# A change to a kernel

A Trainium2 kernel in raw Bass. Each change is traced through the code before it is run; then its result is given, and at the end why.

## The inputs

The reference program's inputs, by name, type and shape:

~~~text
x: float32 [64, 128, 512]
ctx_2048: float32 [64, 128, 512]
L0_attn_Wq: float32 [512, 512]
L0_attn_bq: float32 [512]
L0_attn_Wk: float32 [512, 512]
L0_attn_bk: float32 [512]
L0_attn_Wv: float32 [512, 512]
L0_attn_bv: float32 [512]
L0_attn_Wo: float32 [512, 512]
L0_attn_bo: float32 [512]
L0_xattn_Wi: float32 [1536, 16]
L0_xattn_bi: float32 [16]
L0_xattn_Wf: float32 [1536, 16]
L0_xattn_bf: float32 [16]
L0_xattn_ln_scale: float32 [512]
L0_ffn_select_weight: float32 [8, 512, 8]
L0_ffn_select_mean_diff: float32 [8, 512]
L0_ffn_imp_center: float32 [8]
L0_ffn_imp_slope: float32 [8]
L0_ffn_lora_update: float32 [8, 512, 8]
L0_ffn_lora_degen: float32 [8, 512, 8]
L0_ffn_bias_w: float32 [8, 512]
L0_ffn_debias_w: float32 [8, 512]
~~~

## The kernel

This version passes the check below. Parts that the changes do not touch are left out, as marked.

~~~python
from collections import namedtuple
from contextlib import ExitStack
import concourse.bass as bass
from concourse import mybir
ALU = mybir.AluOpType
ACT = mybir.ActivationFunctionType
AX_X = mybir.AxisListType.X
F32 = mybir.dt.float32
F32R = mybir.dt.float32r
BF16 = mybir.dt.bfloat16
P = 128
NT = 64
E = 512
CH = E // P
H = 16
D = E // H
HD = D + 1
G = 16
GW = 32 + H
NX = 8
NR = 8
NW = 2 * NX * NR + NX
NL = NX * NR + NX
LN_EPS = 1e-5
ML_EPS = 1e-6
LAGS = 6
PADS = 7
PEEL = 10
class Tile:
    def __init__(self, k, regs=None, dma=None, u=None):
        self.k, self.regs, self.dma, self.u = k, regs, dma, u
    def older(self, n):
        return Tile(self.k - n, self.regs, self.dma, self.u)
    def parity(self):
        return self.k % 2
    def real(self):
        return self.regs is not None or 0 <= self.k < NT
    def index(self):
        return self.k if self.u is None else self.u * 2 + self.k
def upto(tile, back=0):
    if tile.regs is None:
        return min(max(tile.k + 1 - back, 0), NT)
    return tile.regs[tile.k + 1 - back]
def upto_quarter(tile, j):
    if tile.regs is None:
        return 4 * tile.k + j + 1
    return tile.regs[("quarter", 4 * tile.k + j + 1)]
def landed(tile, pieces):
    if tile.dma is None:
        return 16 * pieces * (tile.k // 2 + 1)
    return tile.dma[(pieces, tile.k // 2 + 1)]
def stored(tile):
    return 16 * tile.k if tile.dma is None else tile.dma[("out", tile.k)]
def bass_decoder(nc, x, ctx, wq, wk, wv, wo, bqkv, bo, rope, ident, mask_l, mask_r, head_rows,
                 w_gate, b_gate, ln_scale, w_expert, debias, degen, expert_rows, out):
    with ExitStack() as stack:
        def sb(name, shape, dt=F32):
            return stack.enter_context(nc.sbuf_tensor(name, shape, dt))
        def sem(name):
            return stack.enter_context(nc.semaphore(name))
# ... lines 61 to 79 left out
        degen_sb = sb("degen_sb", [NL, E])
# ... lines 81 to 87 left out
        QT = sb("QT", [P, E])
        KT = sb("KT", [P, E])
        VT = sb("VT", [P, E])
        VG = sb("VG", [P, CH, P])
        neg_max = sb("neg_max", [P, 4, 4])
        ex = sb("ex", [P, 4, 4, 32])
        PT = sb("PT", [P, 4, 4, 32])
# ... lines 95 to 116 left out
        FM = sb("FM", [H, P])
# ... lines 118 to 121 left out
        m_dram = nc.dram_tensor("m_rows", (2, H, P), F32, kind="Internal").ap()
# ... lines 123 to 135 left out
        rs2 = sb("rs2", [P, 1])
        x2 = [sb(f"x2_{i}", [P, E]) for i in range(2)]
        rs2sq = sb("rs2sq", [P, 1])
        x2sq = [sb(f"x2sq{i}", [P, 1]) for i in range(2)]
# ... lines 140 to 146 left out
        f_s = sb("f_s", [P, NX])
        f_u = sb("f_u", [P, NX])
        f_v = sb("f_v", [P, NX])
        f_e = sb("f_e", [P, NX])
        f_e1 = sb("f_e1", [P, NX])
        gate = sb("gate", [P, NX])
        g_max = sb("g_max", [P, 1])
        g_key = sb("g_key", [P, NX])
        g_kmax = sb("g_kmax", [P, 1])
        g_rest = [sb(f"g_rest{i}", [P, 1]) for i in range(2)]
        L = sb("L", [P, NL])
        LT = sb("LT", [NL, P])
        y3 = [sb(f"y3_{i}", [P, E]) for i in range(2)]
        st3 = sb("st3", [P, 6])
        mv3 = sb("mv3", [P, 2])
        ve3 = sb("ve3", [P, 1])
        rs3 = sb("rs3", [P, 1])
        yo = sb("yo", [P, E])
        quad = stack.enter_context(nc.psum_tensor("quad", [P, 4, 512], F32))
        bank = {i: stack.enter_context(nc.psum_tensor(f"bank{i}", [P, 512], F32)) for i in range(4, 8)}
        once = """const_in w_in bias_step prod_set shift_ps scale_set
            shift_set pads_set high_set low_set center_set""".split()
        each = """xT_ps xhigh_sb xlow_sb q_ps k_ps v_ps QT_sb KT_sb VT_sb VG_ps VG_sb xres_sb
            S_ps max_sb sub_sb ex_sb sum_sb rec_sb exn_sb PT_sb
            O_ps Ohigh_sb Olow_sb proj_ps r1_sb st1_sb mv1_sb ve1_sb rs1_sb x1_sb
            x1T_ps x1T_sb cT_ps cT_sb c1_ps c1_sb gate_ps gs_sb gabs_sb gexp_sb gln_sb logf_sb
            Fs_sb a_sb M_sb FM_sb aT_ps acol_sb QK_ps H_ps Hs_sb sq_sb
            hn0_sb hn1_sb hn2_sb hnn_sb hvar_sb hve_sb hrs_sb y1_sb y2_sb r2_sb
            st2_sb mv2_sb ve2_sb rs2_sb x2_sb rs2sq_sb
            x2T_ps x2T_sb F_ps fz_sb fz2_sb fn1_sb fn2_sb fn3_sb fs_sb fu_sb fv_sb fe_sb fe1_sb
            gate_sb gmax_sb gkey_sb gkmax_sb oh_sb L_sb LT_ps LT_sb Y_ps y3_sb st3_sb mv3_sb
            ve3_sb rs3_sb yo_sb""".split()
        four = "Dx_sb Dm_sb C_sb".split()
        two = "x_in c_in r_in mb_in".split()
        semaphores = {n: sem(n) for n in once + each + ["y_out", "m_out"]}
        semaphores |= {n: [sem(f"{n}{j}") for j in range(4)] for n in four}
        semaphores |= {n: [sem(f"{n}{j}") for j in range(2)] for n in two}
        s = namedtuple("Semaphores", semaphores)(**semaphores)
        w_in = [[Dx[0][:, i].rearrange("p c n -> p (c n)") for i in range(CH)],
                [Dx[1][:, i].rearrange("p c n -> p (c n)") for i in range(CH)],
                [Mb[0][:, 4 * c:4 * c + 4, :].rearrange("p g n -> p (g n)") for c in range(CH)],
                [Mb[1][:, 4 * c:4 * c + 4, :].rearrange("p g n -> p (g n)") for c in range(CH)]]
        bias_in = [t[0:1, :] for t in (y3[0], y3[1], yo)]
        bias_rest = [t[0:1, :] for t in (x1[0], x1[1], x2[0])]
        consts = [
            *[(bias_in[n], bqkv[:, n * E:(n + 1) * E]) for n in range(3)], (bo_sb[:], bo.broadcast_to([P, E])), (id_sb[:], ident),
            (wg_sb[:], w_gate.rearrange("(m c p) n -> p m c n", p=P, c=CH)), (bg_sb[:], b_gate),
            (lns_sb[:], ln_scale.broadcast_to([P, E])), (wx_sb[:], w_expert.rearrange("(c p) n -> p c n", p=P)),
            (debias_sb[:], debias.rearrange("(c p) n -> p c n", p=P)), (degen_sb[:], degen),
            (xrow_sb[:], expert_rows.unsqueeze(0).broadcast_to([P, 3, NX])),
        ]
        CONST_IN = 16 * len(consts)
        def flat(t):
            return t[:].rearrange("p w v n -> p (w v n)")
        def chunks(t):
            return t[:].rearrange("p c n -> p (c n)")
        def edge(eng, t, *pairs):
            if t.regs is None:
                for semaphore, back in pairs:
                    eng.wait_ge(semaphore, upto(t, back))
        def steps(eng, step, stop=NT):
            for k in range(PEEL):
                step(Tile(k))
            with eng.Fori(PEEL // 2, stop // 2) as u:
                regs = {k: eng.snap(u * 2 + k) for k in range(-LAGS - 2, 3)}
                dma = {(n, k): eng.snap(u * (16 * n) + 16 * n * k) for n in (1, 4) for k in range(-1, 2)}
                dma |= {("out", k): eng.snap(u * 32 + 16 * k) for k in range(-LAGS, 2)}
                for k in range(2):
                    step(Tile(k, regs, dma, u))
            for k in range(stop, NT + LAGS):
                step(Tile(k))
# ... lines 218 to 220 left out
        def _(sp):
            for dst, src in consts:
                sp.dma_start(dst, src).then_inc(s.const_in, 16)
            def load_x(t):
                for w in range(4):
                    rows = xb[t.parity()][32 * w:32 * w + 32, :]
                    sp.dma_start(rows, x_v[t.index(), w]).then_inc(
                        s.x_in[t.parity()], 16)
            def load_res(t):
                sp.dma_start(xr[t.parity()][:], x[t.index()]).then_inc(s.r_in[t.parity()], 16)
            def load_ctx(t):
                sp.dma_start(cb[t.parity()][:], ctx[t.index()]).then_inc(s.c_in[t.parity()], 16)
            def store(t):
                sp.wait_ge(s.yo_sb, upto(t))
                sp.dma_start(out[t.index()], yo[:]).then_inc(s.y_out, 16)
            def spread_M(t):
                sp.wait_ge(s.M_sb, upto(t))
                edge(sp, t, (s.Dx_sb[3], 2))
                sp.dma_start(m_dram[t.parity()], M_row[:]).then_inc(s.m_out, 16)
                sp.wait_ge(s.m_out, stored(t.older(-1)))
                sp.dma_start(Mb[t.parity()][:], m_dram[t.parity()].unsqueeze(0).broadcast_to([P, H, P])).then_inc(
                    s.mb_in[t.parity()], 16)
# ... lines 243 to 249 left out
            def step(a):
# ... lines 251 to 254 left out
                if n1.real():
                    sp.wait_ge(s.cT_ps, upto(n1, 2))
                    load_ctx(n1)
                    sp.wait_ge(s.r1_sb, upto(n1, 2))
                    load_res(n1)
                if f.real():
# ... lines 261 to 266 left out
        def _(pe):
            mm = nc.tensor.matmul
            def transposes(dst, src):
                for c in range(CH):
                    last = nc.tensor.transpose(dst[:, c * P:(c + 1) * P], src[:, c * P:(c + 1) * P], id_sb[:])
                return last
            def bias(b, n):
                mm(bank[b][:], ones_bf[:], bias3[:, n * E:(n + 1) * E], start=True, stop=False)
            def product(b, high, low, n, first):
                for c in range(CH):
                    mm(bank[b][:], high[:, c, :], w_high[n][:, c, :], start=first and c == 0, stop=False)
                    mm(bank[b][:], high[:, c, :], w_low[n][:, c, :], start=False, stop=False)
                for c in range(CH):
                    last = mm(bank[b][:], low[:, c, :], w_high[n][:, c, :], start=False, stop=c == CH - 1)
                return last
            def p_xT(t):
                pe.wait_ge(s.x_in[t.parity()], landed(t, 4))
                edge(pe, t, (s.cT_sb, 1), (s.r1_sb, 2), (s.x1T_sb, 2))
                transposes(bank[5], xb[t.parity()]).then_inc(s.xT_ps, 1)
            def p_q(t):
                if t.k == 0 and t.regs is None:
                    pe.wait_ge(s.low_set, 4)
                pe.wait_ge(s.xlow_sb, upto(t))
                edge(pe, t, (s.xhigh_sb, 0), (s.VT_sb, 1), (s.VG_sb, 1), (s.fn1_sb, 5))
                bias(4, 0)
                product(4, x_high, x_low, 0, False).then_inc(s.q_ps, 1)
            def p_k(t):
                pe.wait_ge(s.x2T_sb, upto(t, 4))
                edge(pe, t, (s.xhigh_sb, 0), (s.xlow_sb, 0), (s.Hs_sb, 3), (s.acol_sb, 2), (s.y3_sb, 6), (s.LT_sb, 6))
                bias(6, 1)
                product(6, x_high, x_low, 1, False).then_inc(s.k_ps, 1)
            def p_v(t):
                edge(pe, t, (s.xhigh_sb, 0), (s.xlow_sb, 0), (s.VG_sb, 1), (s.QT_sb, 0), (s.fn1_sb, 4))
                bias(4, 2)
                product(4, x_high, x_low, 2, False).then_inc(s.v_ps, 1)
            def p_VG(t):
                pe.wait_ge(s.VT_sb, upto(t))
                edge(pe, t, (s.QT_sb, 0), (s.fn1_sb, 4))
                transposes(bank[4], VT).then_inc(s.VG_ps, 1)
            def a_S(t):
                for j in range(4):
                    pe.wait_ge(s.C_sb[j], upto(t, 2))
                edge(pe, t, (s.QT_sb, 0), (s.KT_sb, 0), (s.Ohigh_sb, 1), (s.Olow_sb, 1))
                for w in range(4):
                    mm(quad[:, w, 0:P], pair_l[:], pair_r[:], start=True, stop=True, skip_group_check=True)
                for v in range(4):
                    for c in range(4):
                        cols = slice(v * P + 32 * c, v * P + 32 * c + 32)
                        for w in range(4):
                            rows = slice(32 * w, 32 * w + 32)
                            last = mm(quad[32 * c:32 * c + 32, w, 32 * v:32 * v + 32], QT[rows, cols], KT[rows, cols],
                                      start=False, stop=True, skip_group_check=True, tile_position=(32 * w, 32 * c))
                last.then_inc(s.S_ps, 1)
            def a_O(t):
                pe.wait_ge(s.pads_set, PADS)
                pe.wait_ge(s.PT_sb, upto(t))
                pe.wait_ge(s.VG_sb, upto(t))
                edge(pe, t, (s.sub_sb, 0), *[(s.C_sb[j], 2) for j in range(4)])
                for v in range(4):
                    for w in range(4):
                        for c in range(4):
                            rows = slice(32 * c, 32 * c + 32)
                            last = mm(quad[32 * w:32 * w + 32, c, 32 * v:32 * v + 32], VG[rows, v, 32 * w:32 * w + 32],
                                      PT[rows, w, v, :], start=True, stop=True, skip_group_check=True,
                                      tile_position=(32 * c, 32 * w))
                last.then_inc(s.O_ps, 1)
            def a_proj(t):
                pe.wait_ge(s.Olow_sb, upto(t))
                edge(pe, t, (s.Ohigh_sb, 0), (s.cT_sb, 0), (s.xlow_sb, -1), (s.x1T_sb, 1))
                high = O_high[:].rearrange("p (c n) -> p c n", n=P)
                low = O_low[:].rearrange("p (c n) -> p c n", n=P)
                product(5, high, low, 3, True).then_inc(s.proj_ps, 1)
            def m_cT(t):
                pe.wait_ge(s.c_in[t.parity()], landed(t, 1))
                edge(pe, t, (s.xlow_sb, 0), (s.r1_sb, 1), (s.x1T_sb, 1))
                transposes(bank[5], cb[t.parity()]).then_inc(s.cT_ps, 1)
            def m_c1(t):
                edge(pe, t, (s.cT_sb, 0), (s.gs_sb, 0), (s.Hs_sb, 1))
                for c in range(CH):
                    last = mm(bank[7][:, c * P:(c + 1) * P], cT[t.parity()][:, c, :], center[:], start=True, stop=True)
                last.then_inc(s.c1_ps, 1)
            def m_x1T(t):
                pe.wait_ge(s.x1_sb, upto(t))
                edge(pe, t, (s.cT_sb, 0), (s.xlow_sb, -1), (s.r1_sb, 0))
                transposes(bank[5], x1[t.parity()]).then_inc(s.x1T_ps, 1)
            def m_gate(t):
                pe.wait_ge(s.x1T_sb, upto(t))
                edge(pe, t, (s.cT_sb, 0), (s.c1_sb, 1), (s.Hs_sb, 2))
                for n in range(CH):
                    mm(bank[7][0:GW, 0:P], wg_sb[:, 0, n, :], x1T[t.parity()][:, n, :], start=(n == 0), stop=False)
                for n in range(CH):
                    last = mm(bank[7][0:GW, 0:P], wg_ctx[:, n, :], cT[t.parity()][:, n, :], start=False,
                              stop=(n == CH - 1))
                last.then_inc(s.gate_ps, 1)
            def m_aT(t):
                pe.wait_ge(s.pads_set, PADS)
                pe.wait_ge(s.FM_sb, upto(t))
                pe.wait_ge(s.Hs_sb, upto(t, 1))
                edge(pe, t, (s.y3_sb, 5), (s.x2T_sb, 3), (s.KT_sb, -1), (s.LT_sb, 4))
                nc.tensor.transpose(bank[6][:, 0:H], a_row[:], id_sb[0:H, 0:H])
                nc.tensor.transpose(bank[6][:, H:2 * H], FM[:], id_sb[0:H, 0:H]).then_inc(s.aT_ps, 1)
            def m_QK(t):
                for j in range(3):
                    pe.wait_ge(s.Dm_sb[j], upto(t))
                edge(pe, t, (s.x1T_sb, 0), (s.cT_sb, 0), (s.sub_sb, -1), (s.Ohigh_sb, -1), (s.Olow_sb, -1))
                for n in range(CH):
                    for j in range(4):
                        rows = slice(32 * j, 32 * j + 32)
                        last = mm(quad[:, j, n * P:(n + 1) * P], cT[t.parity()][rows, n, :], x1T[t.parity()][rows, n, :],
                                  start=True, stop=True)
                last.then_inc(s.QK_ps, 1)
            def m_H(t):
                pe.wait_ge(s.LT_sb, upto(t, 3))
                for j in range(4):
                    pe.wait_ge(s.C_sb[j], upto(t))
                edge(pe, t, (s.c1_sb, 0), (s.acol_sb, 0), (s.y3_sb, 4), (s.x2T_sb, 2), (s.KT_sb, -2), (s.gs_sb, -1))
                for h in range(H):
                    last = mm(bank[6 + h // 8][:, (h % 8) * HD:(h % 8 + 1) * HD], Dx[t.parity()][:, h % 4, h // 4, :],
                              c1[:, h, :], start=True, stop=True)
                last.then_inc(s.H_ps, 1)
            def x_x2T(t):
                pe.wait_ge(s.x2_sb, upto(t))
                edge(pe, t, (s.Hs_sb, -1), (s.acol_sb, -2), (s.y3_sb, 2), (s.KT_sb, -3), (s.LT_sb, 2))
                transposes(bank[6], x2[t.parity()]).then_inc(s.x2T_ps, 1)
            def x_F(t):
                pe.wait_ge(s.x2T_sb, upto(t))
                pe.wait_ge(s.QT_sb, upto(t, -4))
                edge(pe, t, (s.VT_sb, -3), (s.VG_sb, -3))
                for c in range(CH):
                    last = mm(bank[4][:, 0:NW], x2T[:, c, :], wx_sb[:, c, :], start=(c == 0), stop=(c == CH - 1))
                last.then_inc(s.F_ps, 1)
            def x_LT(t):
                pe.wait_ge(s.L_sb, upto(t))
                pe.wait_ge(s.KT_sb, upto(t, -5))
                edge(pe, t, (s.Hs_sb, -2), (s.acol_sb, -3), (s.y3_sb, 1), (s.x2T_sb, -1))
                nc.tensor.transpose(bank[6][0:NL, 0:P], L[:], id_sb[:]).then_inc(s.LT_ps, 1)
            def x_Y(t):
                pe.wait_ge(s.acol_sb, upto(t, -4))
                edge(pe, t, (s.LT_sb, 0), (s.Hs_sb, -3), (s.x2T_sb, -1), (s.KT_sb, -5))
                mm(bank[6][:], LT[:], degen_sb[:], start=True, stop=True).then_inc(s.Y_ps, 1)
            pe.wait_ge(s.const_in, CONST_IN)
            pe.wait_ge(s.prod_set, 3)
            pe.wait_ge(s.pads_set, PADS)
            for c in range(CH):
                last = mm(bank[4][:, 0:NW], ones_f[:], wx_prod[:, c, :], start=(c == 0), stop=(c == CH - 1))
            last.then_inc(s.shift_ps, 1)
            pe.wait_ge(s.shift_set, 1)
            pe.wait_ge(s.bias_step, 15)
            pe.wait_ge(s.center_set, 11)
            def step(a):
                b, c, d, e, f, g = [a.older(n) for n in range(1, 7)]
                if c.real():
                    m_gate(c)
                if b.real():
                    a_S(b)
                if d.real():
                    m_H(d)
                if b.real():
                    p_v(b)
                    m_cT(b)
                if c.real():
                    m_aT(c)
                    m_c1(c)
                if b.real():
                    p_VG(b)
                if g.real():
                    x_Y(g)
                if a.real():
                    p_xT(a)
                if b.real():
                    a_O(b)
                if e.real():
                    x_x2T(e)
                if a.real():
                    p_q(a)
                if b.real():
                    a_proj(b)
                if a.real():
                    p_k(a)
                if c.real():
                    m_QK(c)
# ... lines 448 to 455 left out
        def _(act):
            go = nc.scalar.activation
            def p_xT(t):
                act.wait_ge(s.xT_ps, upto(t))
                edge(act, t, (s.q_ps, 1), (s.k_ps, 1), (s.v_ps, 1))
                go(chunks(x_high), bank[5][:], ACT.Copy).then_inc(s.xhigh_sb, 1)
            def p_VG(t):
                act.wait_ge(s.VG_ps, upto(t))
                edge(act, t, (s.O_ps, 1))
                go(chunks(VG), bank[4][:], ACT.Copy).then_inc(s.VG_sb, 1)
            def a_exp(t):
                act.wait_ge(s.sub_sb, upto(t))
                edge(act, t, (s.sum_sb, 1), (s.PT_sb, 1))
                go(flat(ex), flat(ex), ACT.Exp).then_inc(s.ex_sb, 1)
            def a_O(t):
                act.wait_ge(s.O_ps, upto(t))
                edge(act, t, (s.proj_ps, 1))
                go(O_high[:].rearrange("p (g c n) -> p c g n", c=4, n=2),
                   quad[:, :, 0:P].rearrange("p c (g n) -> p c g n", n=2), ACT.Copy).then_inc(s.Ohigh_sb, 1)
            def m_cT(t):
                act.wait_ge(s.cT_ps, upto(t))
                edge(act, t, (s.c1_ps, 2), (s.gate_ps, 2), (s.QK_ps, 2))
                go(chunks(cT[t.parity()]), bank[5][:], ACT.Copy).then_inc(s.cT_sb, 1)
            def m_c1(t):
                act.wait_ge(s.c1_ps, upto(t))
                edge(act, t, (s.H_ps, 1))
                go(c1[:, :, 0:D], bank[7][:].rearrange("p (h d) -> p h d", d=D), ACT.Copy).then_inc(s.c1_sb, 1)
            def m_x1T(t):
                act.wait_ge(s.x1T_ps, upto(t))
                edge(act, t, (s.gate_ps, 2), (s.QK_ps, 2))
                go(chunks(x1T[t.parity()]), bank[5][:], ACT.Copy).then_inc(s.x1T_sb, 1)
            def m_gs(t):
                act.wait_ge(s.gate_ps, upto(t))
                edge(act, t, (s.gabs_sb, 1), (s.logf_sb, 1), (s.a_sb, 1))
                go(gs[:], bank[7][0:GW, 0:P], ACT.Identity, bias=bg_sb[:]).then_inc(s.gs_sb, 1)
            def m_softplus(t):
                act.wait_ge(s.gabs_sb, upto(t))
                go(g_exp[32:GW, :], g_abs[32:GW, :], ACT.Exp).then_inc(s.gexp_sb, 1)
                act.wait_ge(s.gexp_sb, upto(t))
                edge(act, t, (s.logf_sb, 1))
                go(g_ln[32:GW, :], g_exp[32:GW, :], ACT.Ln, bias=1.0).then_inc(s.gln_sb, 1)
            def m_acol(t):
                act.wait_ge(s.aT_ps, upto(t))
                edge(act, t, (s.hn0_sb, 2))
                go(a_col[t.parity()][:], bank[6][:, 0:H], ACT.Copy)
                go(eFM[t.parity()][:], bank[6][:, H:2 * H], ACT.Exp, scale=-1.0).then_inc(s.acol_sb, 1)
            def m_Dx(t, j):
                if j == 2:
                    act.wait_ge(s.mb_in[t.parity()], landed(t, 1))
                    act.wait_ge(s.acol_sb, upto(t))
                    act.wait_ge(s.H_ps, upto(t, 2))
                for n in range(CH):
                    h = 4 * n + j
                    last = go(Dx[t.parity()][:, j, n, :], Mb[t.parity()][:, h, :], ACT.Exp,
                              bias=a_col[t.parity()][:, h:h + 1], scale=-1.0)
                last.then_inc(s.Dx_sb[j], 1)
            def m_Hs(t):
                act.wait_ge(s.H_ps, upto(t))
                edge(act, t, (s.hn1_sb, 1), (s.y1_sb, 1))
                for m in range(2):
                    last = go(Hs[:, 8 * m:8 * m + 8, :], bank[6 + m][:, 0:8 * HD].rearrange("p (h d) -> p h d", d=HD),
                              ACT.Copy)
                last.then_inc(s.Hs_sb, 1)
            def r_sq(t):
                act.wait_ge(s.Hs_sb, upto(t))
                edge(act, t, (s.hvar_sb, 1))
                go(sq[:], Hs[:, :, 0:D], ACT.Square).then_inc(s.sq_sb, 1)
            def x_x2T(t):
                act.wait_ge(s.x2T_ps, upto(t))
                edge(act, t, (s.F_ps, 1))
                go(chunks(x2T), bank[6][:], ACT.Copy).then_inc(s.x2T_sb, 1)
            def x_exp(t):
                act.wait_ge(s.fv_sb, upto(t))
                edge(act, t, (s.fe1_sb, 1))
                go(f_e[:], f_v[:], ACT.Exp, scale=-1.0).then_inc(s.fe_sb, 1)
            def x_LT(t):
                act.wait_ge(s.LT_ps, upto(t))
                edge(act, t, (s.Y_ps, 1))
                go(LT[:], bank[6][0:NL, 0:P], ACT.Copy).then_inc(s.LT_sb, 1)
            nc.scalar.preload_act_table_set("natural_log_exp_and_others")
            act.wait_ge(s.const_in, CONST_IN)
            act.wait_ge(s.w_in, 16 * 4 * CH)
            act.wait_ge(s.scale_set, 1)
            for n in range(4):
                for c in range(CH):
                    last = go(w_high[n][:, c, :], w_in[n][c], ACT.Copy)
                last.then_inc(s.high_set, 1)
            act.wait_ge(s.low_set, 4)
            act.wait_ge(s.pads_set, PADS)
            def step(a):
                b, c, d, e, f = [a.older(n) for n in range(1, 6)]
                if d.real():
                    r_sq(d)
                if f.real():
                    x_exp(f)
                if b.real():
                    m_cT(b)
                if c.real():
                    m_acol(c)
                if b.real():
                    p_VG(b)
                if a.real():
                    p_xT(a)
                if b.real():
                    a_O(b)
                if c.real():
                    m_c1(c)
                    m_Dx(c, 2)
                    m_Dx(c, 0)
                    m_Dx(c, 1)
                if e.real():
                    x_x2T(e)
                if c.real():
                    m_Dx(c, 3)
                if b.real():
                    m_x1T(b)
                    m_gs(b)
                    m_softplus(b)
                if f.real():
                    x_LT(f)
                if a.real():
                    a_exp(a)
                if c.real():
                    m_Hs(c)
            steps(act, step)
        @block.gpsimd
        def _(pool):
            tt = nc.gpsimd.tensor_tensor
            def p_xres(t):
                pool.wait_ge(s.r_in[t.parity()], landed(t, 1))
                pool.wait_ge(s.r1_sb, upto(t, 2))
                tt(xr[t.parity()][:], xr[t.parity()][:], bo_sb[:], ALU.add).then_inc(s.xres_sb, 1)
            def a_scale(t):
                pool.wait_ge(s.rec_sb, upto(t))
                tt(ex[:], ex[:], w_rec[:].unsqueeze(3).broadcast_to([P, 4, 4, 32]), ALU.mult).then_inc(s.exn_sb, 1)
            def m_mask(t, j):
                pool.wait_ge(s.pads_set, PADS)
                pool.wait_ge(s.Dx_sb[j], upto(t))
                nc.gpsimd.affine_select(Dx[t.parity()][:, j], Dx[t.parity()][:, j], compare_op=ALU.is_ge, fill=0.0, base=0,
                                        pattern=[[0, CH], [1, P]],
                                        channel_multiplier=-1).then_inc(s.Dm_sb[j], 1)
            def r_pow(t):
                pool.wait_ge(s.hve_sb, upto(t))
                edge(pool, t, (s.y1_sb, 1))
                tt(h_rs[:], h_ve[:], half_neg[:], ALU.pow).then_inc(s.hrs_sb, 1)
            def r_y2(t):
                pool.wait_ge(s.y1_sb, upto(t))
                tt(r2[:], r2[:], lns_sb[:], ALU.mult).then_inc(s.y2_sb, 1)
            def r_r2(t):
                pool.wait_ge(s.y2_sb, upto(t))
                edge(pool, t, (s.x1_sb, 0))
                tt(r2[:], r2[:], x1[t.parity()][:], ALU.add).then_inc(s.r2_sb, 1)
            def rsqrt(t, ve, rs, ve_sem, rs_sem, used):
                pool.wait_ge(ve_sem, upto(t))
                edge(pool, t, (used, 1))
                tt(rs[:], ve[:], half_neg[:, 0:1], ALU.pow).then_inc(rs_sem, 1)
            pool.wait_ge(s.const_in, CONST_IN)
            nc.gpsimd.memset(half_neg[:], -0.5).then_inc(s.pads_set, 1)
            nc.gpsimd.memset(c1[:], 1.0).then_inc(s.pads_set, 1)
            tt(wg_ctx[:], wg_sb[:, 1], wg_sb[:, 2], ALU.add).then_inc(s.pads_set, 1)
            pool.wait_ge(s.pads_set, PADS)
            pool.wait_ge(s.high_set, 4)
# ... lines 618 to 647 left out
        def _(dve):
# ... lines 649 to 652 left out
            def turn(dst, b):
                return nc.vector.transpose(dst[:].rearrange("p (g h n) -> p h g n", h=H, n=2), bank[b][:])
            def p_QT(t):
                dve.wait_ge(s.q_ps, upto(t))
                edge(dve, t, (s.S_ps, 1))
                turn(QT, 4).then_inc(s.QT_sb, 1)
            def p_KT(t):
                dve.wait_ge(s.k_ps, upto(t))
                edge(dve, t, (s.S_ps, 1))
                turn(KT, 6).then_inc(s.KT_sb, 1)
            def p_VT(t):
                dve.wait_ge(s.v_ps, upto(t))
                edge(dve, t, (s.VG_ps, 1))
                turn(VT, 4).then_inc(s.VT_sb, 1)
            def p_low(t):
                dve.wait_ge(s.xhigh_sb, upto(t))
                edge(dve, t, (s.q_ps, 1), (s.k_ps, 1), (s.v_ps, 1))
                tt(chunks(x_low), bank[5][:], chunks(x_high), ALU.subtract).then_inc(s.xlow_sb, 1)
            scores = quad[:, :, 0:P].rearrange("p w (v n) -> p w v n", n=32)
            def a_max(t):
                dve.wait_ge(s.S_ps, upto(t))
                red(neg_max[:], scores, AX_X, ALU.max, negate=True).then_inc(s.max_sb, 1)
            def a_sub(t):
                dve.wait_ge(s.max_sb, upto(t))
                edge(dve, t, (s.PT_sb, 1))
                tt(ex[:], scores, neg_max[:].unsqueeze(3).broadcast_to([P, 4, 4, 32]), ALU.add).then_inc(s.sub_sb, 1)
            def a_sum(t):
                dve.wait_ge(s.ex_sb, upto(t))
                red(w_sum[:], ex[:], AX_X, ALU.add).then_inc(s.sum_sb, 1)
            def a_rec(t):
                dve.wait_ge(s.sum_sb, upto(t))
                edge(dve, t, (s.exn_sb, 1))
                nc.vector.reciprocal(w_rec[:], w_sum[:]).then_inc(s.rec_sb, 1)
            def a_PT(t):
                dve.wait_ge(s.exn_sb, upto(t))
                edge(dve, t, (s.O_ps, 1))
                nc.vector.transpose(flat(PT), flat(ex)).then_inc(s.PT_sb, 1)
            def a_low(t):
                dve.wait_ge(s.Ohigh_sb, upto(t))
                edge(dve, t, (s.proj_ps, 1))
                tt(O_low[:].rearrange("p (g c n) -> p c g n", c=4, n=2),
                   quad[:, :, 0:P].rearrange("p c (g n) -> p c g n", n=2),
                   O_high[:].rearrange("p (g c n) -> p c g n", c=4, n=2), ALU.subtract).then_inc(s.Olow_sb, 1)
            def norm_stats(t, r, st, mv, ve, st_sem, mv_sem, ve_sem):
                edge(dve, t, (ve_sem, 1))
                nc.vector.bn_stats(st[:], r[:]).then_inc(st_sem, 1)
                dve.wait_ge(s.pads_set, PADS)
                dve.wait_ge(st_sem, upto(t))
                nc.vector.bn_aggr(mv[:], st[:]).then_inc(mv_sem, 1)
                dve.wait_ge(mv_sem, upto(t))
                ts(ve[:], mv[:, 1:2], LN_EPS, None, ALU.add).then_inc(ve_sem, 1)
            def a_r1(t):
                dve.wait_ge(s.proj_ps, upto(t))
                dve.wait_ge(s.xres_sb, upto(t))
                tt(r1[:], bank[5][:], xr[t.parity()][:], ALU.add).then_inc(s.r1_sb, 1)
            def a_stats(t):
                dve.wait_ge(s.r1_sb, upto(t))
                edge(dve, t, (s.rs1_sb, 1))
                norm_stats(t, r1, st1, mv1, ve1, s.st1_sb, s.mv1_sb, s.ve1_sb)
            def a_x1(t):
                dve.wait_ge(s.rs1_sb, upto(t))
                edge(dve, t, (s.r2_sb, 2), (s.x1T_ps, 2))
                ts(x1[t.parity()][:], r1[:], mv1[:, 0:1], rs1[:], ALU.subtract, ALU.mult).then_inc(s.x1_sb, 1)
            def m_abs(t):
                dve.wait_ge(s.gs_sb, upto(t))
                edge(dve, t, (s.gexp_sb, 1))
                stt(out=g_abs[32:GW, :], in0=gs[32:GW, :], scalar=-1.0, in1=gs[32:GW, :], op0=ALU.mult,
                    op1=ALU.min).then_inc(s.gabs_sb, 1)
            def m_scan(t):
# ... lines 722 to 725 left out
                nc.vector.tensor_tensor_scan(Fs[:], log_f[:], zeros[:], 0.0, ALU.add,
                                             ALU.add).then_inc(s.Fs_sb, 1)
                dve.wait_ge(s.Fs_sb, upto(t))
                edge(dve, t, (s.aT_ps, 1))
# ... lines 730 to 735 left out
                dve.wait_ge(s.M_sb, upto(t))
                tt(FM[:], Fs[:], M_row[:], ALU.add).then_inc(s.FM_sb, 1)
            def m_C(t, j):
                dve.wait_ge(s.QK_ps, upto(t))
                dve.wait_ge(s.Dm_sb[j], upto(t))
                stt(out=Dx[t.parity()][:, j], in0=quad[:, j, :].rearrange("p (c n) -> p c n", n=P),
                    scalar=float(D) ** -0.5, in1=Dx[t.parity()][:, j], op0=ALU.mult, op1=ALU.mult).then_inc(s.C_sb[j], 1)
            def r_norm(t):
                dve.wait_ge(s.Hs_sb, upto(t))
                dve.wait_ge(s.acol_sb, upto(t))
                stt(out=h_n0[:], in0=Hs[:, :, D], scalar=-1.0, in1=eFM[t.parity()][:], op0=ALU.mult,
                    op1=ALU.max).then_inc(s.hn0_sb, 1)
                dve.wait_ge(s.hn0_sb, upto(t))
                tt(h_n1[:], Hs[:, :, D], h_n0[:], ALU.max).then_inc(s.hn1_sb, 1)
                dve.wait_ge(s.hn1_sb, upto(t))
                ts(h_n2[:], h_n1[:], ML_EPS, 1e18, ALU.add, ALU.min).then_inc(s.hn2_sb, 1)
                dve.wait_ge(s.hn2_sb, upto(t))
                stt(out=h_nn[:], in0=h_n2[:], scalar=ML_EPS, in1=h_n2[:], op0=ALU.mult, op1=ALU.mult).then_inc(s.hnn_sb, 1)
            def r_var(t):
                dve.wait_ge(s.sq_sb, upto(t))
                red(h_var[:], sq[:], AX_X, ALU.add).then_inc(s.hvar_sb, 1)
                dve.wait_ge(s.hvar_sb, upto(t))
                dve.wait_ge(s.hnn_sb, upto(t))
                edge(dve, t, (s.hrs_sb, 1))
                stt(out=h_ve[:], in0=h_var[:], scalar=1.0 / D, in1=h_nn[:], op0=ALU.mult, op1=ALU.add).then_inc(s.hve_sb, 1)
            def r_y(t):
                dve.wait_ge(s.hrs_sb, upto(t))
                dve.wait_ge(s.x2_sb, upto(t, 1))
                tt(r2[:].rearrange("p (h d) -> p h d", d=D), Hs[:, :, 0:D],
                   h_rs[:].unsqueeze(2).broadcast_to([P, H, D]), ALU.mult).then_inc(s.y1_sb, 1)
            def r_stats(t):
                dve.wait_ge(s.r2_sb, upto(t))
                edge(dve, t, (s.rs2_sb, 1))
                norm_stats(t, r2, st2, mv2, ve2, s.st2_sb, s.mv2_sb, s.ve2_sb)
            def r_x2(t):
                dve.wait_ge(s.rs2_sb, upto(t))
                tt(rs2sq[:], rs2[:], rs2[:], ALU.mult).then_inc(s.rs2sq_sb, 1)
                dve.wait_ge(s.y3_sb, upto(t, 2))
                edge(dve, t, (s.x2T_ps, 2))
                ts(x2[t.parity()][:], r2[:], mv2[:, 0:1], rs2[:], ALU.subtract, ALU.mult)
                dve.wait_ge(s.rs2sq_sb, upto(t))
                ts(x2sq[t.parity()][:], mv2[:, 1:2], rs2sq[:], float(E), ALU.mult, ALU.mult).then_inc(s.x2_sb, 1)
            nw = NX * NR
            def x_shift(t):
                dve.wait_ge(s.F_ps, upto(t))
                edge(dve, t, (s.L_sb, 1), (s.fn2_sb, 1))
                tt(fz[:], bank[4][:, 0:2 * nw], wx_shift[:, 0:2 * nw], ALU.subtract).then_inc(s.fz_sb, 1)
                stt(out=f_n1[:], in0=bank[4][:, 2 * nw:NW], scalar=-2.0, in1=wx_shift[:, 2 * nw:NW],
                    op0=ALU.mult, op1=ALU.add).then_inc(s.fn1_sb, 1)
            def x_choose(t):
                dve.wait_ge(s.fz_sb, upto(t))
                tt(fz2[:], fz[:, 0:nw].rearrange("p (n r) -> p n r", r=NR),
                   fz[:, 0:nw].rearrange("p (n r) -> p n r", r=NR), ALU.mult).then_inc(s.fz2_sb, 1)
                dve.wait_ge(s.fn1_sb, upto(t))
                dve.wait_ge(s.x2_sb, upto(t))
                ts(f_n2[:], f_n1[:], x2sq[t.parity()][:], None, ALU.add).then_inc(s.fn2_sb, 1)
                dve.wait_ge(s.fz2_sb, upto(t))
                red(f_sc[:], fz2[:], AX_X, ALU.add)
                dve.wait_ge(s.fn2_sb, upto(t))
                nc.vector.reciprocal(f_n3[:], f_n2[:]).then_inc(s.fn3_sb, 1)
                dve.wait_ge(s.fn3_sb, upto(t))
                tt(f_s[:], f_sc[:], f_n3[:], ALU.mult).then_inc(s.fs_sb, 1)
                dve.wait_ge(s.fs_sb, upto(t))
                tt(f_u[:], f_s[:], xrow_sb[:, 0, :], ALU.subtract).then_inc(s.fu_sb, 1)
                dve.wait_ge(s.fu_sb, upto(t))
                edge(dve, t, (s.fe_sb, 1))
                tt(f_v[:], f_u[:], xrow_sb[:, 1, :], ALU.mult).then_inc(s.fv_sb, 1)
            def x_gate(t):
                dve.wait_ge(s.fe_sb, upto(t))
                ts(f_e1[:], f_e[:], 1.0, None, ALU.add).then_inc(s.fe1_sb, 1)
                dve.wait_ge(s.fe1_sb, upto(t))
                nc.vector.reciprocal(gate[:], f_e1[:]).then_inc(s.gate_sb, 1)
                dve.wait_ge(s.gate_sb, upto(t))
                red(g_max[:], gate[:], AX_X, ALU.max).then_inc(s.gmax_sb, 1)
                dve.wait_ge(s.gmax_sb, upto(t))
                stt(out=g_key[:], in0=gate[:], scalar=g_max[:], in1=xrow_sb[:, 2, :], op0=ALU.is_equal,
                    op1=ALU.mult).then_inc(s.gkey_sb, 1)
                edge(dve, t, (s.y3_sb, 2))
                ts(g_rest[t.parity()][:], g_max[:], -1.0, 2.0, ALU.mult, ALU.add)
                dve.wait_ge(s.gkey_sb, upto(t))
                red(g_kmax[:], g_key[:], AX_X, ALU.max).then_inc(s.gkmax_sb, 1)
                dve.wait_ge(s.gkmax_sb, upto(t))
                edge(dve, t, (s.LT_ps, 1))
                ts(L[:, nw:NL], g_key[:], g_kmax[:], g_max[:], ALU.is_equal, ALU.mult).then_inc(s.oh_sb, 1)
                dve.wait_ge(s.oh_sb, upto(t))
                tt(L[:, 0:nw].rearrange("p (n r) -> p n r", r=NR),
                   fz[:, nw:2 * nw].rearrange("p (n r) -> p n r", r=NR),
                   L[:, nw:NL].unsqueeze(2).broadcast_to([P, NX, NR]), ALU.mult).then_inc(s.L_sb, 1)
            def x_y3(t):
                dve.wait_ge(s.Y_ps, upto(t))
                dve.wait_ge(s.x2_sb, upto(t))
                edge(dve, t, (s.yo_sb, 2))
                stt(out=y3[t.parity()][:], in0=x2[t.parity()][:], scalar=g_rest[t.parity()][:], in1=bank[6][:],
                    op0=ALU.mult, op1=ALU.add).then_inc(s.y3_sb, 1)
            def x_stats(t):
                dve.wait_ge(s.y3_sb, upto(t))
                edge(dve, t, (s.rs3_sb, 1))
                norm_stats(t, y3[t.parity()], st3, mv3, ve3, s.st3_sb, s.mv3_sb, s.ve3_sb)
            def x_yo(t):
                dve.wait_ge(s.rs3_sb, upto(t))
                dve.wait_ge(s.y_out, stored(t))
                ts(yo[:], y3[t.parity()][:], mv3[:, 0:1], rs3[:], ALU.subtract, ALU.mult).then_inc(s.yo_sb, 1)
            nc.vector.memset(bias3[:], 0.0)
            nc.vector.memset(zeros[:], 0.0).then_inc(s.pads_set, 1)
            nc.vector.memset(ones_f[:], 1.0).then_inc(s.pads_set, 1)
            nc.vector.memset(ones_bf[:], 1.0).then_inc(s.pads_set, 1)
# ... lines 842 to 853 left out
            dve.wait_ge(s.center_set, 11)
            tt(center[:], center[:], id_sb[:], ALU.add).then_inc(s.pads_set, 1)
            dve.wait_ge(s.w_in, 16 * 4 * CH)
            for c in range(CH):
                ts(w_in[0][c], w_in[0][c], float(D) ** -0.5, None, ALU.mult)
            ts(bias_in[0], bias_in[0], float(D) ** -0.5, None, ALU.mult).then_inc(s.scale_set, 1)
            dve.wait_ge(s.scale_set, 1)
            for n in range(3):
# ... lines 862 to 870 left out
            for c in range(CH):
                middle = wx_sb[:, c, 2 * nw:NW]
                tt(wx_prod[:, c, 0:nw].rearrange("p (n r) -> p n r", r=NR),
                   wx_sb[:, c, 0:nw].rearrange("p (n r) -> p n r", r=NR),
                   middle.unsqueeze(2).broadcast_to([P, NX, NR]), ALU.mult)
                last = tt(wx_prod[:, c, nw:2 * nw].rearrange("p (n r) -> p n r", r=NR),
                          wx_sb[:, c, nw:2 * nw].rearrange("p (n r) -> p n r", r=NR),
                          debias_sb[:, c, :].unsqueeze(2).broadcast_to([P, NX, NR]), ALU.mult)
            last.then_inc(s.prod_set, 1)
            tt(wx_prod[:, :, 2 * nw:NW], wx_sb[:, :, 2 * nw:NW], wx_sb[:, :, 2 * nw:NW],
               ALU.mult).then_inc(s.prod_set, 2)
            dve.wait_ge(s.shift_ps, 1)
            nc.vector.tensor_copy(wx_shift[:], bank[4][:, 0:NW]).then_inc(s.shift_set, 1)
# ... lines 884 to 889 left out
            def step(a):
# ... lines 891 to 894 left out
                if f.real():
                    x_choose(f)
                if b.real():
                    a_sum(b)
                    a_rec(b)
                if d.real():
                    r_norm(d)
                if b.real():
                    p_VT(b)
                    a_PT(b)
                if d.real():
                    r_var(d)
                if g.real():
                    x_y3(g)
                if a.real():
                    p_low(a)
                if e.real():
                    r_x2(e)
                if g.real():
                    x_stats(g)
                if b.real():
                    a_low(b)
                if d.real():
                    r_y(d)
                if f.real():
                    x_gate(f)
                if a.real():
                    p_QT(a)
                if b.real():
                    a_r1(b)
# ... lines 925 to 942 left out
def kernel(**inputs):
# ... lines 944 to 953 left out
    cos2, sin2 = np.concatenate([cos, cos], 1), np.concatenate([-sin, sin], 1)
    scale = D ** -0.5
    rope = np.stack([cos2 * scale, sin2 * scale, cos2, sin2], 1).astype(np.float32)
    row_i, col_i = np.arange(P) % 8, np.arange(4 * P) % 8
    mask_l, mask_r = np.zeros((P, P)), np.zeros((P, 4 * P))
# ... lines 959 to 965 left out
    def flat(a):
        return a.transpose(1, 0, 2).reshape(E, NX * NR)
    def gate_rows(a_i, a_f):
        rows = np.zeros((GW, a_i.shape[1]), a_i.dtype)
        rows[0:H], rows[32:GW] = a_i, a_f
        return rows
# ... lines 972 to 992 left out
    for name, a in arrays.items():
        a = np.ascontiguousarray(a)
        ins[f"in_{name}"] = a
        args[name] = nc.dram_tensor(f"in_{name}", a.shape, mybir.dt.from_np(a.dtype), kind="ExternalInput").ap()
    out = nc.dram_tensor("out_dram", (NT, P, E), F32, kind="ExternalOutput").ap()
# ... lines 998 to 1000 left out
~~~

## The check

Each version is built for the chip and then run in the instruction-level simulator with its race detector on. The run must end, and the outputs must be finite and agree with the reference within bounds. A version can fail by a data race, a semaphore race, a deadlock, NaN or inf, wrong values, a read of memory that it has not written, or a refusal by the build. The simulator fills memory that was never written with NaN and refuses most reads of bytes that still belong to an earlier tile. The race detector takes semaphore waits and drains, with what follows from them, as order. Queue order serves between TensorE's matmuls and transposes, except in the row-tile case below; on another engine it does not order a compute instruction's write after an earlier compute instruction's read, whatever the distance. It also counts as data races, when nothing orders them, two engines on one PSUM bank and 32-partition quadrant, reads included; two matmuls from different row tiles of one tiling mode into one bank and quadrant; and two Pool instructions in which different Q7 cores both read or both write the same 16 partitions, the cores being counted from each operand's start partition. A wait on an engine's compute instruction covers its earlier compute instructions. Most reads of SBUF or PSUM bytes last written under another tensor's name are refused, padding included.

## Change 1, to the kernel above

~~~diff
--- before.py
+++ after.py
@@ -156,6 +156,7 @@
         g_rest = [sb(f"g_rest{i}", [P, 1]) for i in range(2)]
         L = sb("L", [P, NL])
         LT = sb("LT", [NL, P])
+        x2r = sb("x2r", [P, E])
         y3 = [sb(f"y3_{i}", [P, E]) for i in range(2)]
         st3 = sb("st3", [P, 6])
         mv3 = sb("mv3", [P, 2])
@@ -175,7 +176,7 @@
             st2_sb mv2_sb ve2_sb rs2_sb x2_sb rs2sq_sb
             x2T_ps x2T_sb F_ps fz_sb fz2_sb fn1_sb fn2_sb fn3_sb fs_sb fu_sb fv_sb fe_sb fe1_sb
             gate_sb gmax_sb gkey_sb gkmax_sb oh_sb L_sb LT_ps LT_sb Y_ps y3_sb st3_sb mv3_sb
-            ve3_sb rs3_sb yo_sb""".split()
+            ve3_sb rs3_sb yo_sb x2r_sb grest_sb""".split()
         four = "Dx_sb Dm_sb C_sb".split()
         two = "x_in c_in r_in mb_in".split()
         semaphores = {n: sem(n) for n in once + each + ["y_out", "m_out"]}
@@ -532,6 +533,10 @@
                 act.wait_ge(s.LT_ps, upto(t))
                 edge(act, t, (s.Y_ps, 1))
                 go(LT[:], bank[6][0:NL, 0:P], ACT.Copy).then_inc(s.LT_sb, 1)
+            def x_rest(t):
+                act.wait_ge(s.grest_sb, upto(t))
+                edge(act, t, (s.x2_sb, 0), (s.y3_sb, 1))
+                go(x2r[:], x2[t.parity()][:], ACT.Copy, scale=g_rest[t.parity()][:]).then_inc(s.x2r_sb, 1)
             nc.scalar.preload_act_table_set("natural_log_exp_and_others")
             act.wait_ge(s.const_in, CONST_IN)
             act.wait_ge(s.w_in, 16 * 4 * CH)
@@ -573,6 +578,7 @@
                     m_softplus(b)
                 if f.real():
                     x_LT(f)
+                    x_rest(f)
                 if a.real():
                     a_exp(a)
                 if c.real():
@@ -770,8 +776,8 @@
             def r_x2(t):
                 dve.wait_ge(s.rs2_sb, upto(t))
                 tt(rs2sq[:], rs2[:], rs2[:], ALU.mult).then_inc(s.rs2sq_sb, 1)
-                dve.wait_ge(s.y3_sb, upto(t, 2))
-                edge(dve, t, (s.x2T_ps, 2))
+                dve.wait_ge(s.x2r_sb, upto(t, 2))
+                edge(dve, t, (s.x2T_ps, 2), (s.fn2_sb, 2))
                 ts(x2[t.parity()][:], r2[:], mv2[:, 0:1], rs2[:], ALU.subtract, ALU.mult)
                 dve.wait_ge(s.rs2sq_sb, upto(t))
                 ts(x2sq[t.parity()][:], mv2[:, 1:2], rs2sq[:], float(E), ALU.mult, ALU.mult).then_inc(s.x2_sb, 1)
@@ -810,8 +816,8 @@
                 dve.wait_ge(s.gmax_sb, upto(t))
                 stt(out=g_key[:], in0=gate[:], scalar=g_max[:], in1=xrow_sb[:, 2, :], op0=ALU.is_equal,
                     op1=ALU.mult).then_inc(s.gkey_sb, 1)
-                edge(dve, t, (s.y3_sb, 2))
-                ts(g_rest[t.parity()][:], g_max[:], -1.0, 2.0, ALU.mult, ALU.add)
+                edge(dve, t, (s.x2r_sb, 2))
+                ts(g_rest[t.parity()][:], g_max[:], -1.0, 2.0, ALU.mult, ALU.add).then_inc(s.grest_sb, 1)
                 dve.wait_ge(s.gkey_sb, upto(t))
                 red(g_kmax[:], g_key[:], AX_X, ALU.max).then_inc(s.gkmax_sb, 1)
                 dve.wait_ge(s.gkmax_sb, upto(t))
@@ -823,10 +829,9 @@
                    L[:, nw:NL].unsqueeze(2).broadcast_to([P, NX, NR]), ALU.mult).then_inc(s.L_sb, 1)
             def x_y3(t):
                 dve.wait_ge(s.Y_ps, upto(t))
-                dve.wait_ge(s.x2_sb, upto(t))
+                dve.wait_ge(s.x2r_sb, upto(t))
                 edge(dve, t, (s.yo_sb, 2))
-                stt(out=y3[t.parity()][:], in0=x2[t.parity()][:], scalar=g_rest[t.parity()][:], in1=bank[6][:],
-                    op0=ALU.mult, op1=ALU.add).then_inc(s.y3_sb, 1)
+                tt(y3[t.parity()][:], bank[6][:], x2r[:], ALU.add).then_inc(s.y3_sb, 1)
             def x_stats(t):
                 dve.wait_ge(s.y3_sb, upto(t))
                 edge(dve, t, (s.rs3_sb, 1))
@@ -904,12 +909,12 @@
                     a_PT(b)
                 if d.real():
                     r_var(d)
+                if e.real():
+                    r_x2(e)
                 if g.real():
                     x_y3(g)
                 if a.real():
                     p_low(a)
-                if e.real():
-                    r_x2(e)
                 if g.real():
                     x_stats(g)
                 if b.real():
~~~

### Trace

1. Hunks in order.
- Adds SBUF tensor `x2r` [P, 512] fp32, one buffer.
- Adds semaphores `x2r_sb`, `grest_sb`.
- ACT: new `x_rest(t)` reads `x2[parity]` and `g_rest[parity]`, and writes `x2r`.
- ACT step: `x_rest(f)` after `x_LT(f)`.
- DVE `r_x2`: the `y3_sb` back-2 wait becomes `x2r_sb` back 2; the edge gains `(s.fn2_sb, 2)`.
- DVE `x_gate`: the edge before `g_rest` becomes `x2r_sb` back 2; the write now increments `grest_sb`.
- DVE `x_y3`: waits `x2r_sb` instead of `x2_sb`; the stt on `x2`, `g_rest`, `bank[6]` becomes an add of `bank[6]` and `x2r`.
- DVE step: `r_x2(e)` moves from after `p_low(a)` to before `x_y3(g)`.

2. Resources and operands. `x2r` adds 2 KiB per partition. The lists hold about 100 `each` names plus 12 once, 2 single, 12 from `four` and 8 from `two`, so two more stay below the 256 on the core, of which some are reserved. The ACT operand `scale=g_rest[...]` is a [P, 1] pointer operand, which the Trainium skill's ScalarE page gives as a legal scale. `x_y3` has one PSUM input and one SBUF input, all starting at partition 0. All 512 columns of `x2r` are written by `x_rest` before the first `x_y3`, which waits `x2r_sb >= 1` for tile 0. No build or unwritten-read problem is visible.

3. How `edge` behaves. It waits only under `if t.regs is None`. Steps 0 to 9 are static and wait. The `Fori` from 5 to `stop // 2` uses registers and skips every edge. Each edge must there follow from unconditional waits. The late static steps wait again. Each changed order therefore needs a test with a middle step, for instance a=20: b=19, c=18, d=17, e=16, f=15, g=14.

4. Is `x2[0]` free when `r_x2(16)` writes it? The tile 14 readers are the transposes `x_x2T(14)` and `x_rest(14)`. `r_x2(16)` waits `x2r_sb >= 15`, meaning tile 14. On ACT `x_rest(14)` ran in step 19, after `x_x2T(14)` of step 18, which had waited `x2T_ps`. Both readers are covered. `x2sq[0]` is read by `fn2` of tile 14 in `x_choose(14)`; that precedes `grest_sb` of tile 14 on DVE, which `x_rest(14)` waits for. Covered without the edge.

5. Is `g_rest[1]` free when `x_gate(15)` writes it in step 20? Its previous reader is `x_rest(13)`. `r_x2(16)`, earlier in DVE step 20, has already waited for `x2r_sb >= 15`. That covers tile 13, even with the edge skipped.

6. Is the single `x2r` free when `x_rest(15)` writes it? The reader is `x_y3(14)`, in DVE step 20 ahead of `x_gate(15)`. `x_rest(15)` waits `grest_sb >= 16`, an increment by a later DVE instruction than `x_y3(14)`. The skipped edges `(s.x2_sb, 0), (s.y3_sb, 1)` follow from it. In the other direction `x_y3(14)` waits `x2r_sb >= 15`. The buffer is ordered both ways.

7. Can these waits close a cycle? In step 20 `r_x2(16)` needs `x2r` of tile 14, done in ACT step 19 after DVE's `x_gate(14)` of step 19. `x_rest(15)` needs `x_gate(15)`, which needs `fe_sb` from `x_exp(15)` at the head of the ACT step. Nothing ahead of `x_rest` waits on it. At the start, `r_x2(0)` in step 4 has `upto(t, 2) = max(-1, 0) = 0` and passes; `r_x2(2)` in step 6 needs `x2r_sb >= 1`, supplied in step 5. No cycle in the printed lines.

8. The move in the DVE step leaves one more question: who relied on `x_y3(g)` coming before `r_x2(e)`? Bank 6 is the place. On PE in step 20 the order is `x_Y(14)`, `p_xT(20)`, `a_O(19)`, `x_x2T(16)`. `x_Y(14)` writes `bank[6][:]`, and DVE's `x_y3(14)` reads `bank[6][:]`. Then `x_x2T(16)` writes all of `bank[6]` again by four transposes. What orders that write after the DVE read?

9. `x_x2T` has one unconditional wait, `pe.wait_ge(s.x2_sb, upto(t))`, here `x2_sb >= 17`. Its `(s.y3_sb, 2)` edge is the exact guard, but is skipped in the loop. Before the change, `r_x2(16)` waited `y3_sb` for tile 14 and stood behind `x_y3(14)`, so `x2_sb >= 17` implied that the read was over. After the change both parts are gone: `r_x2(16)` waits `rs2_sb`, `x2r_sb >= 15` and `rs2sq_sb`, and its increment comes before `x_y3(14)` in DVE order.

10. Could another PE wait between `x_Y(14)` and `x_x2T(16)` imply `y3_sb >= 15`? `p_xT(20)` waits `x_in` for a double-buffered load; the lines issuing it are left out. `a_O(19)` waits `PT_sb` and `VG_sb`. `a_PT(19)` stands before `r_var(17)`, so before `x_y3(14)` on DVE. `VG_sb` comes from ACT after `VG_ps`, whose ACT predecessors in step 20 are `r_sq`, `x_exp`, `m_cT` and `m_acol`, fed by instructions that precede `x_y3(14)`. `pads_set` is constant. `rs2_sb` of tile 16 comes from Pool on `ve2_sb`, likewise not on tile 14's y3. No printed wait supplies the order.

11. Peeled check: in step 8, e=4, g=2, and the edge waits `y3_sb >= 3`, so `x_x2T(4)` is held until `x_y3(2)` ends. DVE does not wait on that transpose before `x_y3(2)`, so there is no hang. The fault begins with the loop, at step 10: `x_x2T(6)` against `x_y3(4)`.

12. Other bank 6 users in the loop. `p_k(20)` waits `x2T_sb` of tile 16, which also no longer implies `y3` of tile 14. `m_aT`, `m_H` and `x_LT` come elsewhere in the step. `x_y3(14)` writing `y3[0]` still follows `x2r_sb`, which covers DVE's step 19 `g_rest` write; the placement of `x_yo` is left out.

13. Weighing. The new buffer and both pointer reads are ordered. The forecast rests on steps 8 to 10: in the register loop the PE write of bank 6 by `x_x2T(e)` and the DVE read by `x_y3(g)`, same bank and all four quadrants, have no order. Overwritten expert sums would be a consequence only on some timings, while the missing order is present in each loop trip, so a race report should come first.

Verdict before the run: it fails with a data race (chance of passing: 6 in 100).

### Result

The version failed with a data race.

~~~text
PsumBankConflict: PSUM bank conflict (core 0): PE WRITE(bank6) and the earlier DVE READ(bank6) both use PSUM bank 6, partitions 0-31, and nothing orders them: the earlier instruction is DVE instruction #500 and engine PE is only synchronized with DVE instructions through #499.
Prior Instruction I-7302 : DVE TensorTensor wait:S[x2r_sb]>=R[DVE_tmp_7294] out=[dt.float32@y3_0_set:[[512, 128], [1, 512]]] in=[dt.float32@bank6_set:[[512, 128], [1, 512]], dt.float32@x2r_set:[[512, 128], [1, 512]]] op=AluOpType.add  update:S[y3_sb]++1
Current Instruction I-3697 :  PE Matmult wait:S[x2_sb]>=R[PE_tmp_3694] out=[dt.float32@bank6_set:[[512, 128], [1, 128]]] in=[dt.float32@id_sb_set:[[128, 128], [1, 128]], dt.float32@x2_0_set:[[512, 128], [1, 128]]] start_tensor_calc=True stop_tensor_calc=True is_transpose=True tile_size=(128, 128) tile_position=(0, 0) 
~~~

## Trying a fix

Step 9 found this fault. The message's PE Matmult, waiting x2_sb, is the transpose of x_x2T into bank 6; DVE #500, waiting x2r_sb, is the add of x_y3. PE knows DVE only through #499, so y3_sb must be waited for in the loop too.

~~~diff
--- before.py
+++ after.py
@@ -388,5 +388,6 @@
             def x_x2T(t):
                 pe.wait_ge(s.x2_sb, upto(t))
-                edge(pe, t, (s.Hs_sb, -1), (s.acol_sb, -2), (s.y3_sb, 2), (s.KT_sb, -3), (s.LT_sb, 2))
+                pe.wait_ge(s.y3_sb, upto(t, 2))
+                edge(pe, t, (s.Hs_sb, -1), (s.acol_sb, -2), (s.KT_sb, -3), (s.LT_sb, 2))
                 transposes(bank[6], x2[t.parity()]).then_inc(s.x2T_ps, 1)
             def x_F(t):
~~~

The unconditional wait puts x_x2T(16) after x_y3(14); p_k(20), behind x2T_sb, and m_aT and m_H of the next step inherit that order. Register index t.k - 1 is -5 or -4, inside the printed range. x_Y(14) precedes the wait on PE, and no printed DVE wait before x_y3(14) needs the transpose, so no cycle appears. The left-out step lines and the placement of x_yo are the remaining risk, a small one. Chance of passing: 90 in 100.

The patched version passed the check.

The pass confirms that an unconditional `y3_sb` wait in `x_x2T` removes the reported conflict and closes no cycle; the patched version was not run on a chip. It cures the fault and asks in the loop for just what the edge asked in the static steps. The early `r_x2(e)` stays, but the transposes of `x_x2T(16)` can no longer start before `x_y3(14)` ends, which the shared bank requires. The printed lines show no other place to mend.

## Why change 1 failed

Before the change, two things made `x2_sb` imply the finished read of bank 6: the `y3_sb` wait in `r_x2`, and the place of `r_x2(e)` behind `x_y3(g)` on DVE. The edge that names the order exactly emits nothing in the register loop, so both could not go unless a wait took their place.

The deciding rule is the check's and that of the Trainium skill's PSUM page. By that page a TensorE write overlapping a VectorE read in one bank and quadrant raises `PSUM_COLLISION` and can return wrong data, so a chip is exposed too (not run).

The trace in hindsight. The forecast was right. Steps 8 to 10 decided it, with step 3 supplying the loop rule.

One false count: step 2, "12 once". The `once` list holds 11 names; the verdict does not depend on it.

Step 10 leans on left-out lines for `x_in` and for `m_acol`: its chain runs through `FM_sb` from `m_scan`, whose place in the DVE step is not printed. The message settles that doubt, since PE is synchronized only through #499. Step 11's first pair, `x_x2T(6)` against `x_y3(4)`, agrees with the buffers `x2_0` and `y3_0`, though the message gives no trip number.

Step 12 is right that in the failing version the `x2T_sb` wait of `p_k(20)` no longer implies the `y3` of tile 14, but it misses that `p_k` is not exposed. Ahead of it on PE, `p_q(20)` waits unconditionally for `xlow_sb >= 21`, and `p_low(20)` follows `x_y3(14)` on DVE. `x_x2T(16)` stands before `p_q(20)` on PE, so that wait comes too late for it. In the patched version the `x2T_sb` wait implies the order again.

To carry over. When a producer is moved ahead of another instruction on its engine, or its wait is retargeted, list each semaphore wait elsewhere that relied on that order, and test it in the register loop, where `edge` emits nothing, for PSUM banks as well as for the buffers being changed.
